# A change to a kernel

A Trainium2 kernel in raw Bass. Each change is traced through the code before it is run; then its result is given, and at the end why.

## The inputs

The reference program's inputs, by name, type and shape:

~~~text
x: float32 [2, 256, 256]
ctx_1024: float32 [2, 4096, 256]
mask_BxS2_bk0: bool [2, 4096]
mask_BxS2_ik0: int32 [2, 4096]
L0_xattn_Wq: float32 [256, 256]
L0_xattn_bq: float32 [256]
L0_xattn_Wk: float32 [256, 256]
L0_xattn_bk: float32 [256]
L0_xattn_Wv: float32 [256, 256]
L0_xattn_bv: float32 [256]
L0_xattn_Wo: float32 [256, 256]
L0_xattn_bo: float32 [256]
L0_attn_scale1: float32 [256]
L0_attn_scale2: float32 [256]
L0_attn_gamma: float32 [256]
L0_attn_qkv_w: float32 [768, 256]
L0_attn_proj_w: float32 [256, 256]
L0_attn_proj_b: float32 [256]
L0_attn_conv1_w: float32 [512, 256]
L0_attn_conv1_b: float32 [512]
L0_attn_conv2_w: float32 [256, 512]
L0_attn_conv2_b: float32 [256]
L0_ffn_w1_w: float32 [1024, 256]
L0_ffn_w1_s: float32 [1024]
L0_ffn_w2_w: float32 [1024, 256]
L0_ffn_w2_s: float32 [1024]
L0_ffn_h1_w: float32 [1024, 1024]
L0_ffn_h1_s: float32 [1024]
L0_ffn_h2_w: float32 [1024, 1024]
L0_ffn_h2_s: float32 [1024]
L0_ffn_w3_w: float32 [256, 1024]
L0_ffn_w3_s: float32 [256]
L1_xattn_Wq: float32 [256, 256]
L1_xattn_bq: float32 [256]
L1_xattn_Wk: float32 [256, 256]
L1_xattn_bk: float32 [256]
L1_xattn_Wv: float32 [256, 256]
L1_xattn_bv: float32 [256]
L1_attn_Wq: float32 [256, 256]
L1_attn_Wk: float32 [256, 256]
L1_attn_Wv: float32 [256, 256]
L1_attn_gamma: float32 [1]
L1_ffn_gate_w: float32 [8, 256]
L1_ffn_w_gate: float32 [8, 128, 256]
L1_ffn_w_up: float32 [8, 128, 256]
L1_ffn_w_down: float32 [8, 256, 128]
L2_xattn_Wq: float32 [256, 256]
L2_xattn_bq: float32 [256]
L2_xattn_Wk: float32 [256, 256]
L2_xattn_bk: float32 [256]
L2_xattn_Wv: float32 [256, 256]
L2_xattn_bv: float32 [256]
L2_attn_W_k: float32 [256, 256]
L2_attn_W_v: float32 [256, 256]
L2_attn_W_o: float32 [256, 256]
L2_ffn_router_w: float32 [256, 8]
L2_ffn_router_b: float32 [8]
L2_ffn_routed_w1: float32 [8, 256, 128]
L2_ffn_routed_w3: float32 [8, 256, 128]
L2_ffn_routed_w2: float32 [8, 128, 256]
L2_ffn_shared_w1: float32 [2, 256, 128]
L2_ffn_shared_w3: float32 [2, 256, 128]
L2_ffn_shared_w2: float32 [2, 128, 256]
L3_xattn_q_w: float32 [256, 256]
L3_xattn_q_b: float32 [256]
L3_xattn_k_w: float32 [256, 256]
L3_xattn_k_b: float32 [256]
L3_xattn_v_w: float32 [256, 256]
L3_xattn_v_b: float32 [256]
L3_attn_Wq: float32 [256, 256]
L3_attn_Wk: float32 [256, 256]
L3_attn_Wv: float32 [512, 256]
L3_attn_Wg: float32 [512, 256]
L3_attn_Wo: float32 [256, 512]
L3_attn_gnorm_w: float32 [128]
L3_ffn_wq: float32 [256, 256]
L3_ffn_bq: float32 [256]
L3_ffn_wk: float32 [256, 256]
L3_ffn_bk: float32 [256]
L3_ffn_wv: float32 [256, 256]
L3_ffn_bv: float32 [256]
L3_ffn_wo: float32 [256, 256]
L3_ffn_bo: float32 [256]
L3_ffn_ln1_g: float32 [256]
L3_ffn_ln1_b: float32 [256]
L3_ffn_ln2_g: float32 [256]
L3_ffn_ln2_b: float32 [256]
L3_ffn_wr: float32 [256, 8]
L3_ffn_w1: float32 [8, 256, 1024]
L3_ffn_b1: float32 [8, 1024]
L3_ffn_w2: float32 [8, 1024, 256]
L3_ffn_b2: float32 [8, 256]
~~~

## The kernel

This version passes the check below. Parts that the changes do not touch are left out, as marked.

~~~python
import itertools
from contextlib import ExitStack
import numpy as np
import concourse.bass as bass
from concourse import mybir
ALU = mybir.AluOpType
ACT = mybir.ActivationFunctionType
F32 = mybir.dt.float32
BF16 = mybir.dt.bfloat16
U8 = mybir.dt.uint8
I32 = mybir.dt.int32
AX = mybir.AxisListType.X
T = 512
KEYS = 4096
BIG = float(2 ** 30)
MINUS2 = float(np.array([0xBF80BF80], np.uint32).view(np.float32)[0])
PACK = {
    "c": [("ident", 128), ("triu", 128), ("iota8", 32), ("ones", 128)],
    "s0": [("Wq", 512), ("Wk", 512), ("Wv", 512), ("Wo", 512), ("bq", 2), ("bk", 2), ("bv", 2), ("bo", 256)],
    "s1": [("qkv", 1536), ("proj", 512), ("conv1", 1024), ("conv2", 1024), ("s1", 2), ("s2", 2),
           ("gamma", 256), ("pb", 256), ("c1b", 4), ("c2b", 256), ("bd16", 128)],
    "s2": [("w1", 2048), ("w2", 2048), ("w3", 2048), ("w1s", 8), ("w2s", 8), ("h1s", 8), ("h2s", 8), ("w3s", 256)],
    "s2h": [(f"h{i}", 1024) for i in range(16)],
# ... lines 24 to 27 left out
    "s7": [("Wkp", 1024), ("Wk", 512), ("Wvp", 1024), ("Wo", 1024), ("bd32", 128), ("nsel", 128),
           ("dsel", 128), ("rows", 4)],
# ... lines 30 to 34 left out
    "s11": [("Wq", 1024), ("Wk", 1024), ("Wv", 512), ("Wo", 1024), ("bq", 4), ("bk", 4), ("bv", 256), ("bo", 256),
            ("g1", 2), ("b1n", 2), ("g2", 2), ("b2n", 2), ("wr", 16), ("b1", 64), ("b2", 256), ("dsel", 128),
# ... lines 37 to 39 left out
def places():
    at, where, span = 0, {}, {}
    for stage, entries in PACK.items():
        start = at
        for name, cols in entries:
            where[stage, name] = (at - start, cols)
            at += cols
        span[stage] = (start, at - start)
    return where, span, at
WHERE, SPAN, TOTAL = places()
class Silent:
    def then_inc(self, *a):
        return self
    def op(self, *a, **k):
        return self
    wait_ge = dma_start = matmul = transpose = activation = copy = mul = op
    tensor_scalar = tensor_tensor = tensor_copy = tensor_reduce = reciprocal = op
    memset = bn_stats = bn_aggr = scalar_tensor_tensor = op
class Program:
    def __init__(self, name, e, semaphore, at):
        self.name, self.e, self.semaphore, self.at = name, e, semaphore, at
        self.count, self.seen, self.latest = {}, {}, None
    def inc(self, what, *point, by=1):
        what = f"{self.name}_{what}"
        self.count[what] = self.count.get(what, 0) + by
# ... lines 65 to 70 stand in the diff
        self.at["end", self.name, stage] = self.latest
    def wait_ge(self, *points):
        need = {}
        for p in points:
            if p is None:
                continue
            what, value = self.at.get(p, (None, 0))
            assert what or type(self.e) is Silent, p
            if value > max(self.seen.get(what, 0), need.get(what, 0)):
                need[what] = value
        for what, value in need.items():
            self.seen[what] = value
            self.e.wait_ge(self.semaphore(what), value)
    def wait_last(self):
        what, value = self.latest
# ... lines 86 to 88 left out
class Banks:
    def __init__(self, has):
        self.has, self.busy, self.rings = has, {}, []
    def ring(self, *slots):
        self.rings.append(Ring(self, slots))
        return self.rings[-1]
# ... lines 95 to 100 left out
class Ring:
    def __init__(self, banks, slots):
        self.banks, self.slots, self.i = banks, slots, 0
    def take(self, use, *gone):
        slot = self.slots[self.i % len(self.slots)]
        self.i += 1
        before = [p for b in slot for p in self.banks.busy.get(b, ())]
        for b in slot:
            self.banks.busy[b] = gone
        assert self.banks.has.setdefault(use, slot) == slot, use
        return slot[0], before
def mm(te, o, pairs, first=True, final=True):
    n = len(pairs)
    for k, (l, r) in enumerate(pairs):
        last = te.matmul(o, l, r, start=first and k == 0, stop=final and k == n - 1, skip_group_check=True)
    return last
def mat(a, kt):
    return a.rearrange("p (k o) -> p k o", k=kt)
def tok(i):
    return slice(i * 128, i * 128 + 128)
def up8(a):
    return a.unsqueeze(2).to_broadcast([128, 4, 8])
def perceiver(nc, pack, x_in, ctx_n, ctx_t, mask0, mask1, rows9, out):
    with ExitStack() as ctx:
        def sb(name, shape, dt=F32):
            return ctx.enter_context(nc.sbuf_tensor(name, shape, dt))
        PS = ctx.enter_context(nc.psum_tensor("PS", [128, 8, 512], F32))
# ... lines 128 to 130 left out
        H = sb("H", [128, 4, 256])
        HT = sb("HT", [128, 2, 512])
        CST = sb("CST", [128, SPAN["c"][1]])
        SM = sb("SM", [128, 1200])
        AR = sb("AR", [128, 15640])
        CNf = CN[:].rearrange("p a b -> p (a b)")
        CTf = CT[:].rearrange("p a b -> p (a b)")
        Hf = H[:].rearrange("p a b -> p (a b)")
        named, at, has = {}, {}, {}
# ... lines 140 to 143 left out
        def view(base, off, *shape):
            n = int(np.prod(shape))
            a = base[:, off:off + n]
            if len(shape) == 2:
                a = a.rearrange("p (a b) -> p a b", b=shape[1])
            if len(shape) == 3:
                a = a.rearrange("p (a b c) -> p a b c", b=shape[1], c=shape[2])
            if len(shape) == 4:
                a = a.rearrange("p (a b c d) -> p a b c d", b=shape[1], c=shape[2], d=shape[3])
            return a
# ... lines 154 to 156 left out
        def sm(*shape):
            n = int(np.prod(shape))
            a = view(SM, sm_at[0], *shape)
            sm_at[0] += n
            assert sm_at[0] < 1150
            return a
        def placed(stage, base, off, first=None, end=None):
            names = [name for name, _ in PACK[stage]]
            a = names.index(first) if first else 0
            b = names.index(end) if end else len(names)
            lo = WHERE[stage, names[a]][0]
            hi = WHERE[stage, names[b]][0] if b < len(names) else SPAN[stage][1]
# ... lines 169 to 172 left out
            start = SPAN[stage][0]
            return got, (base[:, off:off + hi - lo], pack[:, start + lo:start + hi])
# ... lines 175 to 178 left out
        banks = Banks(has)
        PB = banks.ring((0,), (1,), (2,), (3,), (4,), (5,))
        def bank(*use):
            return PS[:, banks.of(*use)[0], :]
        KEEP = CST[:, 0:256].bitcast(BF16)
        def keep_pe(pe, n, *name, b=None):
# ... lines 185 to 187 left out
            for _ in range(n):
# ... lines 189 to 196 left out
        def warm(ac, func):
            ac.wait_ge(("one",), ("warmed", warmed[0] - 1) if warmed[0] else None)
            ac.e.activation(one, one, func).then_inc(*ac.inc("warm", "warmed", warmed[0]))
            warmed[0] += 1
        def end_act(ac, stage):
            warm(ac, ACT.Sqrt)
            ac.end(stage)
        def norm_dve(dv, s, src, dst, mv, rs, *points, name="h", scale=1.0, eps=1e-5):
            ve = dv.e
            dv.wait_ge(*points)
            ve.tensor_scalar(rs, mv[:, :, 1], scale, eps, ALU.mult, ALU.add).then_inc(*dv.inc("norm", name + "_var", s))
            dv.wait_ge((name + "_var", s))
            ve.reciprocal(rs, rs).then_inc(*dv.inc("norm", name + "_inv", s))
            for i in range(4):
                dv.wait_ge((name + "_rs", s))
                ve.tensor_scalar(dst[:, i, :], src[:, i, :], mv[:, i, 0:1], rs[:, i:i + 1], ALU.subtract,
                                 ALU.mult).then_inc(*dv.inc("norm", name, s, i))
        def stats_dve(dv, s, src, st, mv, i, name, *points):
            dv.wait_ge(*points)
            dv.e.bn_stats(st[:, i, :], src[:, i, :]).then_inc(*dv.inc("norm", name + "_st", s, i))
            dv.wait_ge((name + "_st", s, i))
            dv.e.bn_aggr(mv[:, i, :], st[:, i, :]).then_inc(*dv.inc("norm", name + "_mv", s, i))
        def norm_act(ac, s, rs, name="h"):
# ... lines 220 to 225 left out
        def rms_act(ac, s, name, src, junk, ss, rs, *points):
            for i in range(4):
                ac.wait_ge(*points[i])
                ac.e.activation(junk[:, i, :], src[:, i, :], ACT.Square, accum_out=ss[:, i:i + 1]).then_inc(
# ... lines 230 to 232 left out
        def rms_dve(dv, s, name, src, dst, ss, rs):
# ... lines 234 to 238 left out
            for i in range(4):
                dv.wait_ge((name + "_rs", s))
                ve.tensor_scalar(dst[:, i, :], src[:, i, :], rs[:, i:i + 1], None, ALU.mult).then_inc(
                    *dv.inc("norm", name, s, i))
        def turn_pe(pe, s, name, src, rows, gone):
            for i in range(4):
                b, before = PB.take((name, s, i), *gone(i))
                pe.wait_ge(*before, (rows, s, i), ("cst",))
                pe.e.transpose(PS[:, b, 0:128], src[:, i, 0:128], ident)
                pe.e.transpose(PS[:, b, 128:256], src[:, i, 128:256], ident).then_inc(
                    *pe.inc("turned", name + "_ps", s, i))
        def turn_out(pr, s, name, dst, which):
            for i in range(which, 4, 2):
                pr.wait_ge((name + "_ps", s, i))
                copy = pr.e.copy if which else pr.e.tensor_copy
                copy(dst[:, :, tok(i)], bank(name, s, i)[:, 0:256].rearrange("p (k t) -> p k t", k=2)).then_inc(
# ... lines 255 to 257 left out
        def add_row_pool(pl, s, row, *points):
            for i in range(4):
                pl.wait_ge(*points)
                pl.e.tensor_tensor(X[:, i, :], X[:, i, :], row, ALU.add).then_inc(*pl.inc("row", "row", s, i))
        def add_x_dve(dv, s, i, use, *points):
            dv.wait_ge(*points)
# ... lines 264 to 292 left out
        def job_halves(kind, n):
            if kind == "k":
                b2, m, c = KEY_JOBS[n]
                s0 = b2 * KEYS + c * 512
# ... lines 297 to 300 left out
        def job_half_pe(pe, ring, kind, n, half):
            cols, pairs, first, final = job_halves(kind, n)[half]
# ... lines 303 to 314 left out
        def job_act(ac, kind, n):
# ... lines 316 to 321 left out
            else:
# ... lines 323 to 325 left out
                ac.e.copy(v[:, :, :, 0:16], ps.rearrange("p (y h r) -> p y h r", y=2, r=16)).then_inc(
# ... lines 327 to 330 left out
        def job_pool(pl, kind, n):
# ... lines 332 to 338 left out
            ge.tensor_tensor(r, r, p[:, 0, :], ALU.subtract).then_inc(*pl.inc("split", "rest", 9, n))
# ... lines 340 to 342 left out
            ge.tensor_tensor(p[:, 2, :], r, p[:, 1, :], ALU.subtract).then_inc(*pl.inc("split", "p2", 9, n))
# ... lines 344 to 351 left out
        def jobs_pool(pl, place, *points):
            for kind, n in JOBS[place]:
                if kind == "k":
                    pl.wait_ge(*points)
                job_pool(pl, kind, n)
        def job_sp(sp, kind, n):
            if kind == "k":
                b2, m, c = KEY_JOBS[n]
                sp.wait_ge(("p2", 9, n))
                sp.e.dma_start(kd9[:, b2, m * 128:m * 128 + 128, c * 512:c * 512 + 512].rearrange("s p t -> p s t"),
                               KP9[n % 2]).then_inc(*sp.lands(f"k_out{n % 2}", "stored", kind, n))
# ... lines 363 to 375 left out
        def begin_act(ac, s, rs, name="h"):
# ... lines 377 to 414 left out
        def xattn(s, W, scale, places, masked):
# ... lines 416 to 421 left out
            OT, CX = HT, Hf.rearrange("p (k t) -> p k t", k=2)
# ... lines 423 to 427 left out
            def pe_part(pe):
# ... lines 429 to 471 left out
                src, Wf, ready = OT, Wv, [("ot", s, i) for i in range(4)]
                if project:
# ... lines 474 to 478 left out
                    src, Wf, ready = CX, mat(W["Wo"], 2), [("cx", s, m) for m in range(2)]
                for i in range(4):
                    b, before = PB.take(("y", s, i), ("x", s, i))
                    pe.wait_ge(*before, *ready)
                    mm(te, PS[:, b, 0:256], [(src[:, kt, tok(i)], Wf[:, kt, :]) for kt in range(2)]).then_inc(
# ... lines 484 to 554 left out
            def act_part(ac):
                ae = ac.e
# ... lines 557 to 564 left out
                for m in range(2):
                    ac.wait_ge(("q2_ps", s, m), ("qt", s, 0), ("qt", s, 1))
                    ae.copy(QN[:, m, :], bank("q2", s, m)).then_inc(*ac.inc("proj", "qn", s, m))
                for what, i, c in xattn_steps():
# ... lines 569 to 572 left out
                    if what == "exps":
                        o = S[i % 2][:, c * 1024:c * 1024 + 1024]
                        ac.wait_ge(("nb", s, i))
                        ae.activation(o, o, ACT.Exp, bias=nb[:, i:i + 1], accum_out=rs[:, i, c:c + 1]).then_inc(
                            *ac.inc("exp", "e", s, i, c))
                    if what == "turn" and c % 2 == 1:
                        ac.wait_ge(("pt_ps", s, i, c), mix_before(i, c), ("q2_ps", s, 1))
                        ae.copy(PT[(i * 8 + c) % 4], bank("pt", s, i, c)).then_inc(*ac.inc("turn", "pt", s, i, c))
# ... lines 581 to 599 left out
        def sync_0(sp):
            se = sp.e
            se.dma_start(*cst_load).then_inc(*sp.lands("cst", "cst"))
            se.dma_start(X[:], x_in.rearrange("b (i p) d -> p (b i) d", p=128)).then_inc(*sp.lands("x_in", "x_in"))
            se.dma_start(*w0_load).then_inc(*sp.lands("w0", "w", 0))
            for b in range(2):
                se.dma_start(MW[b], mask0[b:b + 1, :].partition_broadcast(128)).then_inc(*sp.lands(f"mu{b}", "mu", b))
                for q in range(4 * b, 4 * b + 4):
                    se.dma_start(CT[:, :, q * 1024:q * 1024 + 1024], ctx_t[:, :, q * 1024:q * 1024 + 1024]).then_inc(
# ... lines 609 to 611 left out
            se.dma_start(*w9_load).then_inc(*sp.lands("w9", "w", 9))
            se.dma_start(MI9.rearrange("p (b t) -> p b t", b=2), mask1.rearrange("b (p t) -> p b t", p=128)).then_inc(
# ... lines 614 to 616 left out
            se.dma_start(*qkv_load).then_inc(*sp.lands("w1", "w", 1))
            sp.wait_ge(("bound", 1, 7))
            se.dma_start(*s1_load).then_inc(*sp.lands("w1b", "wb", 1))
# ... lines 620 to 641 left out
        w1 = [("w", 1), ("wb", 1)]
        bm = [(b, m) for b in range(2) for m in range(2)]
        def pe_1(pe):
# ... lines 645 to 649 left out
            for m in range(2):
                b, before = PB.take(("q", 1, m), ("qsq", 1, m))
                pe.wait_ge(*before, *zt, *w1)
# ... lines 653 to 666 left out
            for b2, m in bm:
                q = QF1[:, m, b2 * 256:b2 * 256 + 256]
                b, before = PB.take(("at", 1, b2, m), ("at", 1, b2, m))
                pe.wait_ge(*before, ("km", 1, b2, m), ("ks", 1, b2, m), ("q", 1, 0), ("q", 1, 1))
# ... lines 671 to 674 left out
            for i in range(4):
# ... lines 676 to 678 left out
                pe.wait_ge(*before, ("at", 1, i // 2, 0), ("at", 1, i // 2, 1))
# ... lines 680 to 695 left out
        def dve_1(dv):
            ve = dv.e
            after(dv, 1)
            norm_dve(dv, 1, X, Z1, xmv, s1_rs[1], *x_norm(1), name="z", scale=256.0, eps=0.0)
            def scaled(name, col):
                for i in range(4):
                    for kt in range(2):
                        dv.wait_ge((name + "_ps", 1, i), *w1)
# ... lines 704 to 710 left out
            for b2, m in bm:
# ... lines 712 to 718 left out
                ve.tensor_scalar(KS1[:, b2, m, :], W1["bd16"], c, None, ALU.mult).then_inc(
                    *dv.inc("mixed", "ks", 1, b2, m))
            for b2, m in bm:
                ps, t = bank("at", 1, b2, m), tmp1[:, b2, m * 256:m * 256 + 256]
# ... lines 723 to 727 left out
                ve.tensor_tensor(OT1[:, m, b2 * 256:b2 * 256 + 256], ps[:, 0:256], t, ALU.mult).then_inc(
                    *dv.inc("mixed", "at", 1, b2, m))
# ... lines 730 to 734 left out
                ve.tensor_tensor(y, y, HB1[:, i, :], ALU.add).then_inc(*dv.inc("proj", "yh", 1, i))
# ... lines 736 to 746 left out
        def act_1(ac):
            ae = ac.e
            begin_act(ac, 1, s1_rs[1], "z")
            norm_act(ac, 1, s1_rs[0])
            warm(ac, ACT.Exp)
            jobs_act(ac, JOBS["t1"])
            for m in range(2):
                ac.wait_ge(("q_ps", 1, m))
                ae.activation(QF1[:, m, :], bank("q", 1, m), ACT.Square).then_inc(*ac.inc("square", "qsq", 1, m))
                ac.wait_ge(("qsq", 1, m))
                ae.activation(QF1[:, m, :], QF1[:, m, :], ACT.Exp, scale=-0.5).then_inc(*ac.inc("exp", "q", 1, m))
            for i in range(4):
                ac.wait_ge(("kv_ps", 1, i))
                ae.activation(KV1[:, i, 0:256], bank("kv", 1, i)[:, 0:256], ACT.Square).then_inc(
                    *ac.inc("square", "ksq", 1, i))
                ac.wait_ge(("ksq", 1, i))
                ae.activation(KV1[:, i, 0:256], KV1[:, i, 0:256], ACT.Exp, scale=-0.5).then_inc(*ac.inc("exp", "k", 1, i))
            warm(ac, ACT.Sqrt)
# ... lines 765 to 767 left out
            warm(ac, ACT.Gelu)
            jobs_act(ac, JOBS["t1b"])
            for m in range(4):
                ac.wait_ge(("hd_ps", 1, m), *[("at", 1, b2, m2) for b2, m2 in bm])
                ae.activation(HD1[:, m, :], bank("hd", 1, m), ACT.Gelu, bias=W1["c1b"][:, m:m + 1]).then_inc(
                    *ac.inc("gelu", "hd", 1, m))
            end_act(ac, 1)
        def pool_1(pl):
            ge = pl.e
            pl.wait_ge(*w1)
            ge.tensor_tensor(W1["pb"], W1["pb"], W1["gamma"], ALU.mult).then_inc(*pl.inc("row", "pbg", 1))
            ge.tensor_tensor(W1["c2b"], W1["c2b"], W1["gamma"], ALU.mult).then_inc(*pl.inc("row", "c2g", 1))
            for i in range(4):
                pl.wait_ge(("h", 1, i), ("pbg", 1))
                ge.tensor_tensor(HB1[:, i, :], H[:, i, :], W1["pb"], ALU.add).then_inc(*pl.inc("row", "hb", 1, i))
            jobs_pool(pl, "b1", *[("zt", 1, i, 1) for i in range(4)])
            jobs_pool(pl, "t1")
            for i in range(4):
                pl.wait_ge(("yh", 1, i), *[("z2", 1, j) for j in range(4)])
                ge.tensor_tensor(Y1[:, i, :], Y1[:, i, :], X[:, i, :], ALU.add).then_inc(*pl.inc("row", "xy", 1, i))
            for i in range(4):
                pl.wait_ge(("xy", 1, i), ("c2g", 1))
                ge.tensor_tensor(Y1[:, i, :], Y1[:, i, :], W1["c2b"], ALU.add).then_inc(*pl.inc("row", "xyb", 1, i))
            jobs_pool(pl, "t1b")
# ... lines 792 to 809 stand in the diff
                    *pe.inc("proj", "g_ps", 2, m))
                b, before = PB.take(("u", 2, m), ("h0", 2, m))
# ... lines 812 to 830 stand in the diff
            ve = dv.e
# ... lines 832 to 842 stand in the diff
                    *dv.inc("proj", "y", 2, i))
                dv.wait_ge(("y", 2, i))
                ve.tensor_tensor(X[:, i, :], X[:, i, :], H[:, i, :], ALU.add).then_inc(*dv.inc("x", "x", 2, i))
                x_done(dv, 2, i, ("x", 2, i))
            dv.end(2)
        def act_2(ac):
            ae = ac.e
            begin_act(ac, 2, s2_rs)
# ... lines 851 to 868 stand in the diff
            pl.end(2)
        W3, w3_load = placed("s3", AR, 4096)
        def sync_2(sp):
            se = sp.e
# ... lines 873 to 893 stand in the diff
        def sync_3(sp):
            jobs_sp(sp, "b3", "t3")
            load_context(sp, 3, 1)
            sp.wait_ge(("pt_ps", 3, 2, 7))
            sp.e.dma_start(*w4_load).then_inc(*sp.lands("w4", "w", 4))
            load_context(sp, 6, 0)
        sm_begin()
        s4_rs = sm(4)
        FT4, GT4 = view(AR, 0, 2, 512), view(AR, 1024, 2, 512)
        HV4 = view(AR, 2048, 4, 256)
        P4, PT4 = view(AR, 3072, 4, 256), view(AR, 4096, 4, 256)
        mx4, nb4, sum4, ri4 = sm(4), sm(4), sm(4), sm(4)
        fg4 = [("f", 0), ("f", 1), ("g", 0), ("g", 1)]
        def pe_4(pe):
# ... lines 908 to 911 left out
            for n, m in fg4:
                w = mat(W4["Wq" if n == "f" else "Wk"], 2)
# ... lines 914 to 917 left out
            for i in range(4):
                b, before = PB.take(("v", 4, i), ("v", 4, i))
                pe.wait_ge(*before)
                mm(te, PS[:, b, 0:256], [(HT[:, kt, tok(i)], mat(W4["Wv"], 2)[:, kt, :]) for kt in range(2)]).then_inc(
# ... lines 922 to 934 left out
        def evict_4(pr, which):
            copy = pr.e.copy if which else pr.e.tensor_copy
            for n, m in fg4[which::2]:
                pr.wait_ge((n + "_ps", 4, m))
                copy((FT4 if n == "f" else GT4)[:, m, :], bank(n, 4, m)).then_inc(*pr.inc("proj", n, 4, m))
            for i in range(which, 4, 2):
                pr.wait_ge(("v_ps", 4, i))
                copy(HV4[:, i, :], bank("v", 4, i)[:, 0:256]).then_inc(*pr.inc("proj", "v", 4, i))
        def turned_4(pr, which):
            copy = pr.e.copy if which else pr.e.tensor_copy
            for i in range(which, 4, 2):
                pr.wait_ge(("pt_ps", 4, i))
                copy(PT4[:, i, :], bank("pt", 4, i)[:, 0:256]).then_inc(*pr.inc("turn", "pt", 4, i))
# ... lines 948 to 971 left out
        def act_4(ac):
            begin_act(ac, 4, s4_rs)
            warm(ac, ACT.Exp)
# ... lines 975 to 990 left out
        def sync_4(sp):
            after(sp, 4)
            sp.e.dma_start(*w5_load).then_inc(*sp.lands("w5", "w", 5))
            jobs_sp(sp, "b4", "t4")
        def first_of_max_dve(dv, s, name, src, top, w, m, oh, *points):
            ve = dv.e
            dv.wait_ge(*points)
            ve.tensor_reduce(top, src, AX, ALU.max).then_inc(*dv.inc("route", name + "_top", s))
            dv.wait_ge((name + "_top", s))
            ve.tensor_tensor(w, src, up8(top), ALU.is_equal).then_inc(*dv.inc("route", name + "_eq", s))
# ... lines 1001 to 1013 left out
        def logits_dve(dv, s, lg, row=None):
# ... lines 1015 to 1027 left out
        def rows8_dve(dv, s, dst):
            dv.wait_ge(("rt_ps", s))
            dv.e.tensor_copy(dst, PS[0:8, banks.of("rt", s)[0], :]).then_inc(*dv.inc("route", "rt", s))
        ACC = [PS[:, 6 + i // 2, (i % 2) * 256:(i % 2) * 256 + 256] for i in range(4)]
        def experts(s, W, n, n_gated, R, RT, work, gate_first):
# ... lines 1033 to 1071 left out
            def dve_part(dv):
                ve = dv.e
                rows8_dve(dv, s, RT)
                for e in range(n):
                    g, h, rb = GB[e % 2], HB[e % 3], RB[e % 2]
                    h_free = ("down", s, e - 3) if e > 2 else None
                    if gate_first:
                        dv.wait_ge(("g_ps", s, e), ("rb", s, e), gate_gone(e - 2) if e > 1 else None)
                        ve.tensor_tensor(g, bank("g", s, e), rb, ALU.mult).then_inc(*dv.inc("expert", "g", s, e))
                        dv.wait_ge(("u_ps", s, e), h_free)
# ... lines 1082 to 1084 left out
                    else:
                        dv.wait_ge(("u_ps", s, e), ("g", s, e), h_free)
# ... lines 1087 to 1096 left out
            def act_part(ac):
                ae = ac.e
                for e in range(n):
                    g, rb = GB[e % 2], RB[e % 2]
                    if e < n_gated:
                        ac.wait_ge(("rb_ps", s, e), row_gone(e - 2) if e > 1 else None)
                        ae.copy(rb, bank("rb", s, e)).then_inc(*ac.inc("expert", "rb", s, e))
                    if gate_first:
                        ac.wait_ge(("g", s, e))
                        ae.activation(g, g, ACT.Silu).then_inc(*ac.inc("expert", "silu", s, e))
                    else:
                        ac.wait_ge(("g_ps", s, e), gate_gone(e - 2) if e > 1 else None)
                        ae.activation(g, bank("g", s, e), ACT.Silu).then_inc(*ac.inc("expert", "g", s, e))
# ... lines 1110 to 1112 left out
        lg5, top5, eq5, m5, oh5 = sm(4, 8), sm(4), sm(4, 8), sm(4), sm(4, 8)
# ... lines 1114 to 1147 left out
        def sync_5(sp):
            after(sp, 5)
            sp.e.dma_start(*w6_load).then_inc(*sp.lands("w6", "w", 6))
# ... lines 1151 to 1153 left out
        def sync_6(sp):
# ... lines 1155 to 1157 left out
            sp.e.dma_start(*w7_load).then_inc(*sp.lands("w7", "w", 7))
        ROWS = (0, 0, 0, 1, 1, 2)
        COLS = (0, 1, 2, 0, 1, 0)
        def split_r_dve(dv, key, x, r, bias, scale, *points):
            dv.wait_ge(*points)
            dv.e.tensor_scalar(r, x, bias, scale, ALU.add, ALU.mult).then_inc(*dv.inc("split", "r", *key))
        def split_p0_act(ac, key, p, r, *points):
            ac.wait_ge(("r", *key), *points)
            ac.e.copy(p, r).then_inc(*ac.inc("split", "p0", *key))
        def split_d_dve(dv, key, p, r):
            dv.wait_ge(("p0", *key))
            dv.e.tensor_tensor(r, r, p, ALU.subtract).then_inc(*dv.inc("split", "rest", *key))
        def split_p1_act(ac, key, p, r):
            ac.wait_ge(("rest", *key))
            ac.e.copy(p, r).then_inc(*ac.inc("split", "p1", *key))
        def split_p2_pool(pl, key, p, r, p1):
            pl.wait_ge(("p1", *key))
            pl.wait_last()
            pl.e.tensor_tensor(p, r, p1, ALU.subtract).then_inc(*pl.inc("split", "p2", *key))
# ... lines 1177 to 1198 left out
        def attention(s, QP, KP, VP, CTX, PT, RC, dsel, scale, ready, out, extra=(None, None), free=None):
# ... lines 1200 to 1246 left out
            def act_part(ac):
                for what, u in attention_steps():
                    b2, g, cols = of_unit(u)
                    if what == "score":
                        for y in range(2):
                            b = banks.of("st", s, u, y)[0]
                            ac.wait_ge(("st_ps", s, u), ("mix", s, u - R) if u >= R else None)
                            ac.e.activation(PT[u % R][:, 2 * y:2 * y + 2, :], PS[:, b:b + 2, :], ACT.Exp,
                                            scale=scale).then_inc(*ac.inc("exp", "e", s, u, y))
# ... lines 1256 to 1274 left out
        def values_dve(dv, s, VP, row=None):
# ... lines 1276 to 1279 left out
                    dv.e.tensor_copy(by_head(VP[:, n, :]), p).then_inc(*dv.inc("proj", "v", s, n))
# ... lines 1281 to 1378 left out
        def sync_7(sp):
            se = sp.e
# ... lines 1381 to 1455 left out
        M_ROWS = [slice(64 * e, 64 * e + 49) for e in range(2)]
        R_ROWS = [slice(64 * e, 64 * e + 50) for e in range(2)]
# ... lines 1458 to 1467 left out
        AHEAD = 10
# ... lines 1469 to 1524 left out
        def pe_9(pe):
# ... lines 1526 to 1531 left out
            def best(g, e, b, y):
                b2, pr, _ = of_pair(g // 8)
# ... lines 1534 to 1537 left out
            def score_bank(p, s, e):
                ring = SR9 if 8 * p + s // 2 + AHEAD < 128 else LR9
# ... lines 1540 to 1542 left out
            def score(p, s, e, b, z, rest):
                _, pr, cols = of_pair(p)
                rows, keys = (R_ROWS[e], KR_9[p % 3]) if rest else (M_ROWS[e], KM9[p % 4])
# ... lines 1546 to 1548 left out
            def best_beside(g, e, p, s):
                b, bs = best_bank(g, e), score_bank(p, s, 1 - e)
                for y in range(2):
                    z = best(g, e, b, y)
                    score(p, s, 1 - e, bs, y, 0)
                    last = score(p, s, 1 - e, bs, y, 1)
# ... lines 1555 to 1601 left out
            for what, n, k in pair_steps():
# ... lines 1603 to 1617 left out
                if what == "mix":
                    p, s = n // 16, n % 16
                    b2, pr, _ = of_pair(p)
# ... lines 1621 to 1627 left out
        def dve_9(dv):
# ... lines 1629 to 1650 left out
            def turn_rows(p):
                _, pr, cols = of_pair(p)
# ... lines 1653 to 1655 left out
                    ve.tensor_copy(QQ9[r, pr, 1, cols], bank("rows", p)[:, 0:128].bitcast(BF16)[r, :]).then_inc(
                        *dv.inc("turn", "mrow", 9, p))
# ... lines 1658 to 1661 left out
            for what, n, k in itertools.chain(start_steps(), pair_steps()):
# ... lines 1663 to 1670 left out
                if what == "finish":
                    b2, pr, _ = of_pair(n)
# ... lines 1673 to 1686 left out
        def act_9(ac):
            ae = ac.e
# ... lines 1689 to 1746 left out
        def fetch_m(sp, p, *points):
            b2, pr, _ = of_pair(p)
# ... lines 1749 to 1758 left out
        def fetch_r(sp, p, *points):
            b2, pr, _ = of_pair(p)
# ... lines 1761 to 1770 left out
        def sync_9(sp):
            se = sp.e
# ... lines 1773 to 1916 left out
        def turned_out_10(pr, which):
            copy = pr.e.copy if which else pr.e.tensor_copy
# ... lines 1919 to 1922 left out
        def act_10(ac):
            ae = ac.e
# ... lines 1925 to 1956 left out
        ER = [view(CTf, 0, 4096), view(CTf, 8192, 4096), view(AR, 11100, 4096), view(CTf, 4096, 4096)]
        def load_expert(sp, e, *points):
            s0 = SPAN["s11e"][0] + e * 4096
# ... lines 1960 to 1994 left out
        B11 = banks.ring((0, 1, 2, 3), (4, 5, 6, 7))
# ... lines 1996 to 2018 left out
        def pe_11(pe):
# ... lines 2020 to 2062 left out
            for n in range(7):
                first = n + 1 if n < 3 else 4 if n == 3 else n + 1
# ... lines 2065 to 2067 left out
            for what, e in expert_steps():
# ... lines 2069 to 2089 left out
                if what == "hidden":
                    w1 = mat(ER[e % 4][:, 0:2048], 2)
# ... lines 2092 to 2097 left out
                if what == "result":
                    w2 = mat(ER[e % 4][:, 2048:4096], 8)
# ... lines 2100 to 2255 left out
        def act_11(ac):
            ae = ac.e
# ... lines 2258 to 2270 left out
            for i in (1, 3):
                for kt in range(2):
                    ac.wait_ge(("ht_ps", "11b", i))
                    ae.activation(HT[:, kt, tok(i)], bank("ht", "11b", i)[:, tok(kt)], ACT.Identity,
                                  scale=W11["g2"][:, kt:kt + 1], bias=W11["b2n"][:, kt:kt + 1]).then_inc(
# ... lines 2276 to 2278 left out
            for what, e in expert_steps():
                p = e % 2
                if what == "dispatch":
                    for kt in range(2):
                        ac.wait_ge(("bt_ps", e), ("hh_ps", e - 2, 1) if e > 1 else ("y_ps", 11, 3))
                        ae.activation(BT11[p][:, kt, :], bank("bt", e)[:, tok(kt)], ACT.Identity,
                                      scale=W11["g2"][:, kt:kt + 1], bias=W11["b2n"][:, kt:kt + 1]).then_inc(
# ... lines 2286 to 2310 left out
        def sync_11(sp):
            se = sp.e
# ... lines 2313 to 2395 left out
        def _(eng):
            sync_program(Program("sp", eng, semaphore, at))
        @block.tensor
        def _(eng):
            tensor_program(Program("pe", eng, semaphore, at))
        @block.vector
        def _(eng):
            vector_program(Program("dve", eng, semaphore, at))
        @block.scalar
        def _(eng):
            scalar_program(Program("act", eng, semaphore, at))
        @block.gpsimd
        def _(eng):
# ... lines 2409 to 2470 left out
def _pack(a):
# ... lines 2472 to 2520 left out
    b2 = np.zeros((128, 256), np.float32)
# ... lines 2522 to 2529 left out
    for stage, entries in PACK.items():
        for name, cols in entries:
            o, _ = WHERE[stage, name]
# ... lines 2533 to 2562 left out
~~~

## The check

Each version is built for the chip and then run in the instruction-level simulator with its race detector on. The run must end, and the outputs must be finite and agree with the reference within bounds. A version can fail by a data race, a semaphore race, a deadlock, NaN or inf, wrong values, a read of memory that it has not written, or a refusal by the build. The simulator fills memory that was never written with NaN and refuses most reads of bytes that still belong to an earlier tile.

## Change 1, to the kernel above

~~~diff
--- before.py
+++ after.py
@@ -65,6 +65,10 @@
         assert self.at.get(point, (what,))[0] == what, point
         self.latest = self.at[point] = (what, self.count[what])
         return self.semaphore(what), by
+    def covers(self, what, points):
+        for p in points:
+            made = self.inc(what, *p, by=int(p == points[0]))
+        return made[0], 1
     def lands(self, what, *point):
         return self.inc(what, *point, by=16)
     def end(self, stage):
@@ -792,18 +796,33 @@
             pl.end(1)
         sm_begin()
         s2_rs = sm(4)
+        WS5, WS2 = sm(4, 128), sm(4, 128)
+        WS1 = view(HT[:].rearrange("p a b -> p (a b)"), 0, 4, 128)
         W2 = {}
         for name, cols in PACK["s2"]:
             W2[name] = AR[:, 8192 + WHERE["s2", name][0]:8192 + WHERE["s2", name][0] + cols]
-        hA2, hB2 = view(AR, 0, 8, 512), view(AR, 4096, 8, 512)
-        w12, w22, w32 = mat(W2["w1"], 2), mat(W2["w2"], 2), mat(W2["w3"], 8)
-        HW2 = [Hf.rearrange("p (a b) -> p a b", b=128)] + [view(AR, 8192 + 1024 * k, 8, 128) for k in range(4)]
+        hA2, hB2 = view(AR, 0, 8, 512), view(AR, 8192, 8, 512)
+        w12, w22, w32 = mat(W2["w1"], 2), mat(W2["w2"], 2), view(AR, 6144, 8, 256)
+        HW2 = [[view(AR, at + 512 * k, 4, 128) for k in range(4)] for at in (6144, 4096)]
+        RS1, RS6, RS7 = view(Hf, 0, 4, 256), view(AR, 12288, 4, 256), view(AR, 13312, 4, 256)
+        UP2 = (0, 4, 1, 5, 2, 6, 3, 7)
+        ST2 = banks.ring(*[(k,) for k in range(8)])
+        def half(l, j):
+            return slice(256 * (j ^ l), 256 * (j ^ l) + 256)
+        def quarters(l, a, k0=0, k1=4):
+            return [a[:, 4 * i + k0:4 * i + k1, half(l, j)] for i in range(2) for j in range(2)]
+        def places_2(l, m):
+            return [(hB2, hA2)[l][:, m + 4 * i, half(l, j)] for i in range(2) for j in range(2)]
+        def rows_2(l, part, ks=range(4)):
+            if l == 0:
+                return [("h0", 2, k + 4 * (part > 20)) for k in ks]
+            return [("h1", {11: 12, 12: 11, 21: 22, 22: 21}[part], k) for k in ks]
         def pe_2(pe):
             te = pe.e
             begin_pe(pe, 2)
             turn_all(pe, 2, "ht", H, "h")
             jobs_pe(pe, "t2")
-            for m in range(8):
+            for m in UP2:
                 b, before = PB.take(("g", 2, m), ("g", 2, m))
                 pe.wait_ge(*before, *ht_all(2), ("w12", m // 2))
                 mm(te, PS[:, b, :], [(w12[:, kt, tok(m)], HT[:, kt, :]) for kt in range(2)]).then_inc(
@@ -812,19 +831,35 @@
                 pe.wait_ge(*before)
                 mm(te, PS[:, b, :], [(w22[:, kt, tok(m)], HT[:, kt, :]) for kt in range(2)]).then_inc(
                     *pe.inc("proj", "u_ps", 2, m))
-            src, dst = hA2, hB2
+            def product(b, weights, rows, first, final):
+                return mm(te, PS[:, b, 0:256], [(weights[:, k, :], rows[:, k, :]) for k in range(4)], first, final)
             for l in range(2):
-                for m in range(8):
-                    b, before = PB.take(("l", 2, l, m), (f"h{l + 1}", 2, m))
-                    pe.wait_ge(*before, ("hw", l * 8 + m), *[(f"h{l}", 2, k) for k in range(8)])
-                    w = HW2[(l * 8 + m) % 5]
-                    mm(te, PS[:, b, :], [(w[:, kt, :], src[:, kt, :]) for kt in range(8)]).then_inc(
-                        *pe.inc("proj", "l_ps", 2, l, m))
-                src, dst = dst, src
+                B11, B12, B21, B22 = quarters(l, (hA2, hB2)[l])
+                for m in range(4):
+                    A11, A12, A21, A22 = HW2[m % 2]
+                    b5, before = ST2.take(("m5", l, m), (f"h{l + 1}", 12, m), ("u", l, m))
+                    pe.wait_ge(*before, ("ws5", l, m), *rows_2(l, 22))
+                    product(b5, WS5, B22, True, False).then_inc(*pe.inc("proj", "m5_ps", l, m))
+                    b2, before = ST2.take(("m2", l, m), (f"h{l + 1}", 21, m), ("t", l, m))
+                    pe.wait_ge(*before, ("ws2", l, m), *rows_2(l, 11))
+                    product(b2, WS2, B11, True, False).then_inc(*pe.inc("proj", "m2_ps", l, m))
+                    b1, before = ST2.take(("m1", l, m), ("c22", l, m))
+                    pe.wait_ge(*before, ("ws1", l, m), *[("rs1", l, k) for k in range(4)])
+                    product(b1, WS1, RS1, True, False).then_inc(*pe.inc("proj", "m1_ps", l, m))
+                    pe.wait_ge(("m25", l, m), *[("rs4", l, k) for k in range(4)])
+                    product(b2, A22, B21, False, True).then_inc(*pe.inc("proj", "c21_ps", l, m))
+                    pe.wait_ge(("m5", l, m), *[("rs3", l, k) for k in range(4)])
+                    product(b5, A11, B12, False, True).then_inc(*pe.inc("proj", "c12_ps", l, m))
+                    pe.wait_ge(("m1", l, m), ("ws6", l, m), *[("rs6", l, k) for k in range(4)])
+                    product(b1, A21, RS6, False, True).then_inc(*pe.inc("proj", "c22_ps", l, m))
+                    b7, before = ST2.take(("m7", l, m), ("c11", l, m))
+                    pe.wait_ge(*before, ("ws7", l, m), *[("rs7", l, k) for k in range(4)])
+                    product(b7, A12, RS7, True, True).then_inc(*pe.inc("proj", "m7_ps", l, m))
             for i in range(4):
                 b, before = PB.take(("y", 2, i), ("y", 2, i))
-                pe.wait_ge(*before, ("w3", 2), *[("h2", 2, k) for k in range(8)])
-                mm(te, PS[:, b, 0:256], [(src[:, m, tok(i)], w32[:, m, :]) for m in range(8)]).then_inc(
+                pe.wait_ge(*before, ("w3", 2), *[("h2", part, k) for part in ((12, 22), (11, 21))[i // 2]
+                                                 for k in range(4)])
+                mm(te, PS[:, b, 0:256], [(hA2[:, m, tok(i)], w32[:, m, :]) for m in range(8)]).then_inc(
                     *pe.inc("proj", "y_ps", 2, i))
             pe.end(2)
         def dve_2(dv):
@@ -832,11 +867,100 @@
             after(dv, 2)
             norm_dve(dv, 2, X, H, xmv, s2_rs, *x_norm(2))
             turn_out(dv, 2, "ht", HT, 0)
-            for m in range(8):
+            def weights_52(l, m):
+                A11, A12, A21, A22 = HW2[m % 2]
+                l0, m0 = (l, m - 1) if m else (0, 3)
+                dv.wait_ge(("hw", l, m, 0), ("m5_ps", l0, m0) if l or m else None)
+                ve.tensor_tensor(WS5, A11, A12, ALU.add).then_inc(*dv.inc("weights", "ws5", l, m))
+                dv.wait_ge(("hw", l, m, 1), ("m2_ps", l0, m0) if l or m else None)
+                ve.tensor_tensor(WS2, A21, A22, ALU.add).then_inc(*dv.inc("weights", "ws2", l, m))
+            def weights_1(l, m):
+                A11, A12, A21, A22 = HW2[m % 2]
+                l0, m0 = (l, m - 1) if m else (0, 3)
+                dv.wait_ge(("hw", l, m, 0), ("hw", l, m, 1), ("m1_ps", l0, m0) if l or m else ("u_ps", 2, 7))
+                ve.tensor_tensor(WS1, A11, A22, ALU.add).then_inc(*dv.inc("weights", "ws1", l, m))
+            def weights_67(l, m):
+                A11, A12, A21, A22 = HW2[m % 2]
+                dv.wait_ge(("ws5", l, m), ("ws2", l, m))
+                ve.tensor_tensor(A21, A21, A11, ALU.subtract).then_inc(*dv.inc("weights", "ws6", l, m))
+                ve.tensor_tensor(A12, A12, A22, ALU.subtract).then_inc(*dv.inc("weights", "ws7", l, m))
+            def sums_1(l, k0, k1):
+                B11, _, _, B22 = quarters(l, (hA2, hB2)[l], k0, k1)
+                dv.wait_ge(*rows_2(l, 11, range(k0, k1)), *rows_2(l, 22, range(k0, k1)), ("m1_ps", 0, 3) if l else None)
+                ve.tensor_tensor(RS1[:, k0:k1, :], B11, B22, ALU.add).then_inc(
+                    *dv.covers("rows", [("rs1", l, k) for k in range(k0, k1)]))
+            def sums_67(l, k0, k1):
+                B11, B12, B21, B22 = quarters(l, (hA2, hB2)[l], k0, k1)
+                dv.wait_ge(*[p for part in (11, 12) for p in rows_2(l, part, range(k0, k1))],
+                           ("c22_ps", 0, 3) if l else None)
+                ve.tensor_tensor(RS6[:, k0:k1, :], B11, B12, ALU.add).then_inc(
+                    *dv.covers("rows", [("rs6", l, k) for k in range(k0, k1)]))
+                dv.wait_ge(*[p for part in (21, 22) for p in rows_2(l, part, range(k0, k1))],
+                           ("m7_ps", 0, 3) if l else None)
+                ve.tensor_tensor(RS7[:, k0:k1, :], B21, B22, ALU.add).then_inc(
+                    *dv.covers("rows", [("rs7", l, k) for k in range(k0, k1)]))
+            def difference_4(l, k0, k1):
+                B11, _, B21, _ = quarters(l, (hA2, hB2)[l], k0, k1)
+                dv.wait_ge(("rs7", l, k0))
+                ve.tensor_tensor(B21, B21, B11, ALU.subtract).then_inc(
+                    *dv.covers("rows", [("rs4", l, k) for k in range(k0, k1)]))
+            def difference_3(l, k0, k1):
+                _, B12, _, B22 = quarters(l, (hA2, hB2)[l], k0, k1)
+                dv.wait_ge(("rs6", l, k0))
+                ve.tensor_tensor(B12, B12, B22, ALU.subtract).then_inc(
+                    *dv.covers("rows", [("rs3", l, k) for k in range(k0, k1)]))
+            for m in UP2:
                 dv.wait_ge(("g", 2, m), ("u_ps", 2, m), ("w2s", 2))
                 ve.scalar_tensor_tensor(out=hA2[:, m, :], in0=bank("u", 2, m), scalar=W2["w2s"][:, m:m + 1],
-                                        in1=hB2[:, m, :], op0=ALU.mult, op1=ALU.mult).then_inc(
+                                        in1=hA2[:, m, :], op0=ALU.mult, op1=ALU.mult).then_inc(
                     *dv.inc("proj", "h0", 2, m))
+                if m >= 4:
+                    sums_1(0, m - 4, m - 3)
+                    sums_67(0, m - 4, m - 3)
+                    difference_4(0, m - 4, m - 3)
+                    difference_3(0, m - 4, m - 3)
+                if m == 6:
+                    weights_52(0, 0)
+                    weights_67(0, 0)
+            weights_1(0, 0)
+            for l in range(2):
+                for m in range(4):
+                    last = l == 1 and m == 3
+                    c11, c12, c21, c22 = places_2(l, m)
+                    if l == 1 and m == 0:
+                        sums_67(1, 0, 3)
+                        difference_4(1, 0, 3)
+                    dv.wait_ge(("m2_ps", l, m), ("m5", l, m))
+                    ve.tensor_tensor(c12, bank("m2", l, m)[:, 0:256], c12, ALU.add).then_inc(
+                        *dv.inc("hidden", "m25", l, m))
+                    if l == 1 and m == 0:
+                        sums_67(1, 3, 4)
+                        difference_4(1, 3, 4)
+                        difference_3(1, 3, 4)
+                        difference_3(1, 0, 3)
+                    dv.wait_ge(("m1_ps", l, m), ("m25", l, m))
+                    ve.tensor_tensor(c11, bank("m1", l, m)[:, 0:256], c12, ALU.subtract).then_inc(
+                        *dv.inc("hidden", "m1", l, m))
+                    dv.wait_ge(("c21_ps", l, m), ("m1", l, m))
+                    ve.tensor_tensor(c11, bank("m2", l, m)[:, 0:256], c11, ALU.add).then_inc(
+                        *dv.inc("hidden", "t", l, m))
+                    if not last:
+                        weights_52(*((l, m + 1) if m < 3 else (1, 0)))
+                    dv.wait_ge(("c12_ps", l, m))
+                    ve.tensor_tensor(c22, bank("m5", l, m)[:, 0:256], c12, ALU.subtract).then_inc(
+                        *dv.inc("hidden", "u", l, m))
+                    if not last:
+                        weights_1(*((l, m + 1) if m < 3 else (1, 0)))
+                    dv.wait_ge(("c22_ps", l, m), ("u", l, m))
+                    ve.tensor_tensor(c22, bank("m1", l, m)[:, 0:256], c22, ALU.add).then_inc(
+                        *dv.inc("hidden", "c22", l, m))
+                    if l == 0 and m == 3:
+                        sums_1(1, 0, 4)
+                    if not last:
+                        weights_67(*((l, m + 1) if m < 3 else (1, 0)))
+                    dv.wait_ge(("m7_ps", l, m), ("t", l, m))
+                    ve.tensor_tensor(c11, bank("m7", l, m)[:, 0:256], c11, ALU.add).then_inc(
+                        *dv.inc("hidden", "c11", l, m))
             for i in range(4):
                 dv.wait_ge(("y_ps", 2, i))
                 ve.tensor_tensor(H[:, i, :], bank("y", 2, i)[:, 0:256], W2["w3s"], ALU.mult).then_inc(
@@ -851,18 +975,29 @@
             warm(ac, ACT.Silu)
             turn_out(ac, 2, "ht", HT, 1)
             jobs_act(ac, JOBS["t2"])
-            for m in range(8):
+            for m in UP2:
                 ac.wait_ge(("g_ps", 2, m), ("w2s", 2))
-                ae.activation(hB2[:, m, :], bank("g", 2, m), ACT.Silu, scale=W2["w1s"][:, m:m + 1]).then_inc(
+                ae.activation(hA2[:, m, :], bank("g", 2, m), ACT.Silu, scale=W2["w1s"][:, m:m + 1]).then_inc(
                     *ac.inc("gelu", "g", 2, m))
-            dst = hB2
+            warm(ac, ACT.Gelu)
             for l in range(2):
-                for m in range(8):
-                    ac.wait_ge(("l_ps", 2, l, m), *[(f"h{l}", 2, k) for k in range(8)])
-                    ae.activation(dst[:, m, :], bank("l", 2, l, m), ACT.Gelu,
-                                  scale=W2["h1s" if l == 0 else "h2s"][:, m:m + 1]).then_inc(
-                        *ac.inc("gelu", f"h{l + 1}", 2, m))
-                dst = hA2
+                for m in range(4):
+                    c11, c12, c21, c22 = places_2(l, m)
+                    scale = W2["h1s" if l == 0 else "h2s"]
+                    ac.wait_ge(("m5_ps", l, m))
+                    ae.copy(c12, bank("m5", l, m)[:, 0:256]).then_inc(*ac.inc("gelu", "m5", l, m))
+                    ac.wait_ge(("c21_ps", l, m))
+                    ae.activation(c21, bank("m2", l, m)[:, 0:256], ACT.Gelu, scale=scale[:, m + 4:m + 5]).then_inc(
+                        *ac.inc("gelu", f"h{l + 1}", 21, m))
+                    ac.wait_ge(("c12_ps", l, m), ("u", l, m))
+                    ae.activation(c12, bank("m5", l, m)[:, 0:256], ACT.Gelu, scale=scale[:, m:m + 1]).then_inc(
+                        *ac.inc("gelu", f"h{l + 1}", 12, m))
+                    ac.wait_ge(("c22", l, m))
+                    ae.activation(c22, c22, ACT.Gelu, scale=scale[:, m + 4:m + 5]).then_inc(
+                        *ac.inc("gelu", f"h{l + 1}", 22, m))
+                    ac.wait_ge(("c11", l, m))
+                    ae.activation(c11, c11, ACT.Gelu, scale=scale[:, m:m + 1]).then_inc(
+                        *ac.inc("gelu", f"h{l + 1}", 11, m))
             end_act(ac, 2)
         def pool_2(pl):
             jobs_pool(pl, "b2", *ht_all(2))
@@ -873,21 +1008,24 @@
             s0 = SPAN["s2"][0]
             after(sp, 2)
             src, dst = pack[:, s0:s0 + 4096].rearrange("p (a b) -> p a b", a=4), view(AR, 8192, 4, 1024)
-            for q in range(4):
+            for q in (0, 2, 1, 3):
                 se.dma_start(dst[:, :, 256 * q:256 * q + 256], src[:, :, 256 * q:256 * q + 256]).then_inc(
                     *sp.lands(f"w12_{q}", "w12", q))
                 if q == 0:
                     se.dma_start(AR[:, 14336:8192 + SPAN["s2"][1]], pack[:, s0 + 6144:s0 + SPAN["s2"][1]]).then_inc(
                         *sp.lands("w2s", "w2s", 2))
-            se.dma_start(AR[:, 12288:14336], pack[:, s0 + 4096:s0 + 6144]).then_inc(*sp.lands("w23", "w3", 2))
             jobs_sp(sp, "b2", "t2")
-            for n in range(16):
-                sp.wait_ge(("ht_ps", 2, 3) if n == 0 else ("u_ps", 2, 7) if n < 5 else
-                           ("l_ps", 2, (n - 5) // 8, (n - 5) % 8))
-                s0 = SPAN["s2h"][0] + n * 1024
-                se.dma_start(HW2[n % 5].rearrange("p a b -> p (a b)"), pack[:, s0:s0 + 1024]).then_inc(
-                    *sp.lands(f"hw{n % 5}", "hw", n))
-            sp.wait_ge(("l_ps", 2, 1, 7))
+            for n in range(8):
+                l, m = n // 4, n % 4
+                if n > 1:
+                    sp.wait_ge(("m7_ps", (n - 2) // 4, (n - 2) % 4))
+                for i in range(2):
+                    at = SPAN["s2h"][0] + (8 * l + m + 4 * i) * 1024
+                    se.dma_start(AR[:, (6144, 4096)[m % 2] + 1024 * i:(6144, 4096)[m % 2] + 1024 * i + 1024],
+                                 pack[:, at:at + 1024]).then_inc(*sp.lands(f"hw{m % 2}{i}", "hw", l, m, i))
+            sp.wait_ge(("m7_ps", 1, 2))
+            se.dma_start(AR[:, 6144:8192], pack[:, s0 + 4096:s0 + 6144]).then_inc(*sp.lands("w23", "w3", 2))
+            sp.wait_ge(("m7_ps", 1, 3))
             se.dma_start(*w3_load).then_inc(*sp.lands("w3", "w", 3))
         xattn_3 = xattn(3, W3, 1.0, (5906, 10002, 0), False)
         W4, w4_load = placed("s4", AR, 5906)
~~~

### Trace

1. Hunks in order.
   - `covers`: one increment named by several points.
   - Stage-2 layout: `WS5`/`WS2` in SM, `WS1` in HT, `hA2` at AR 0, `hB2` at 8192, `w32` at 6144, `HW2` slots at 6144 and 4096, `RS1` in H, `RS6`/`RS7` at 12288/13312, plus ring `ST2` over banks 0-7.
   - PE: order `UP2`, then seven products per m.
   - DVE: weight sums, row sums, differences and combinations.
   - ACT: Silu into `hA2`, an m5 copy, four Gelus per m.
   - SP: w12 order, two `hw` DMAs per m, late `w3` load.

2. Is the algebra right? M5=(A11+A12)B22, M2=(A21+A22)B11, M1=(A11+A22)(B11+B22).
   - Bank b2 adds A22(B21-B11), giving C21. Bank b5 adds A11(B12-B22), giving C12. Bank b1 adds (A21-A11)(B11+B12). Bank b7 holds (A12-A22)(B21+B22).
   - DVE: c12=M2+M5, c11=M1-M2-M5, then +C21 and +M7, which is C11. c22=C12-(M2+M5)=M3-M2, then +M1+M6, which is C22.
   - These are Strassen's identities and every sign agrees.

3. Are the quarters placed right? For l=0 output C12 goes to `hB2` columns 256:512. For l=1 `half(1,0)` is 256:512, so B11 is the old C12, and `rows_2(1,11)` names `("h1",12,k)`. Likewise 12 maps to 11, 21 to 22 and 22 to 21. At the end c12 and c22 lie in columns 0:256, and y for i=0,1 waits on parts (12, 22). The swap is consistent.

4. Does `covers` count right? For k 0..2 the increments are 1, 0, 0. All three points hold the same count and the instruction gets `made[0], 1`. Correct.

5. AR spans: `hA2` 0-4096, slots 4096-8192, `hB2` 8192-12288 over w1/w2, RS6/RS7 12288-14336, scales from 14336.
   - Who first overwrites w1/w2? The ACT copy of c12, after `("m5_ps",0,0)`. PE issues that after u_ps 7, and matmuls complete in order.
   - `w3` no longer lands at 12288, so RS6 and RS7 are free of it.
   - SM takes 4+1024=1028 columns against 1150; the body of `sm_begin` is left out.

6. WS1 lies on HT. Its first write waits on `("u_ps",2,7)`, the last entry of `UP2`, so no later product reads HT. RS1 lies on H, whose transposes precede the up projections. h0 follows u_ps, and `sums_1` waits on h0, so that order is carried.

7. Weight slots. n=0 fills 6144, n=1 fills 4096, n=2 waits on m7_ps(0,0). That product is the last reader of slot 0, and PE had already waited on ws1, ws6 and ws7, so DVE has finished there too. n=7 waits on m7_ps(1,1). `w3` at 6144 waits on m7_ps(1,2), the last user of slot 0. The stage-3 load at 4096 waits on m7_ps(1,3). Each `hw` semaphore has one DMA in flight. What `after(sp, 2)` covers is left out.

8. In-place weights: ws6 writes A21, which ws2 read; ws7 writes A12, which ws5 read. `dv.wait_ge(("ws5", l, m), ("ws2", l, m))` precedes both. WS1 uses A11 and A22, which never change. Rewrites of WS5, WS2 and WS1 wait on the preceding m5_ps, m2_ps and m1_ps; for (1,0) that is (0,3).

9. Row sums. At m=4 in `UP2`, h0 of 0 and 4 exist. RS6 and RS7 are formed before B21 and B12 are changed, with waits on rs7 and rs6. For l=1, RS1 waits on m1_ps(0,3), RS6 on c22_ps(0,3), RS7 on m7_ps(0,3). The split 0..2, then 3 fills all four k.

10. Deadlock at the layer change? DVE at (0,3) calls `sums_1(1,0,4)`, needing h1 parts 12 and 21. ACT gives these after c21_ps, c12_ps and u(0,3), all earlier on DVE. Next `sums_67(1,0,3)` needs parts 11 and 22 of k≤2, done. PE m5 and m2 of (1,0) need parts 21 and 12, done. DVE issues m25(1,0), then k=3; ACT has done `("h1",11,3)` before its m5 copy of (1,0). PE then gets rs4 and rs3. No cycle appears.

11. PSUM walk: m=0 takes banks 0,1,2,3 for m5,m2,m1,m7; m=1 takes 4-7; m=2 returns to 0-3. The 32 takes wrap evenly. Resumed groups have start False and are alone in their banks, so their written bits survive. PE resumes b2 after m25, b5 after the ACT copy, b1 after DVE m1. The release points name every last reader.

12. Two readers of one bank? For b5, ACT's second read waits on `("u", l, m)`. For b2, DVE `t` waits on c21_ps and m1, while ACT's Gelu waits only on `("c21_ps", l, m)`. Nothing printed orders these two reads. The Trainium skill's PSUM page says a ScalarE read with a VectorE read in one bank and quadrant collides on silicon. Neither access changes a byte, so this is a data race only if the detector counts two reads; the printed text does not settle that.

13. DVE chains: m25 waits on m2_ps and the ACT copy, m1 on m25, t on m1, c22 on u, c11 on t. ACT overwrites c12 after u, which also follows DVE m1's read. In l=1 the outputs go to `hA2`, whose layer-0 PE readers precede m5_ps(1,0). Each `tensor_tensor` has at most one PSUM input, so the operands are legal.

14. Up projections: w12 parts load 0,2,1,3 and PE waits by m//2 (m=0→0, 4→2, 2→1, 6→3). ACT writes `hA2` and DVE multiplies in place after `("g",2,m)`. Sound.

15. Does fp32 precision suffer? Products are subtracted and recombined, which enlarges rounding somewhat. Later routing picks maxima, so a close tie could flip, but the growth over two layers is small.

16. Weighing: waits, spans and algebra close. The riskiest new access is the in-place change of B21 and B12, closed by the waits on rs7 and rs6. The only open fault is the unordered pair of reads of bank m2, possible only if read-read counts as a conflict; rounding comes next. The forecast is a pass, with B as the main alternative.

Verdict before the run: it passes the check (chance of passing: 69 in 100).

### Result

The version failed with a data race.

~~~text
PsumBankConflict: PSUM bank conflict (core 0): DVE READ(PS) and the earlier Activation READ(PS) both use PSUM bank 1, partitions 0-31, and nothing orders them: the earlier instruction is Activation instruction #97 and engine DVE is only synchronized with Activation instructions through #96.
Prior Instruction I-12181 : ACT Activation wait:S[pe_proj]>=49 out=[dt.float32@AR_set+10240:[[15640, 128], [1, 256]]] in=[dt.float32@PS_set+512:[[4096, 128], [1, 256]], 0, dt.float32@AR_set+14356:[[15640, 128], [1, 1]], 0] func=ActivationFunctionType.Gelu  update:S[act_gelu]++1
Current Instruction I-9603 : DVE TensorTensor wait:S[dve_hidden]>=2 out=[dt.float32@AR_set+8192:[[15640, 128], [1, 256]]] in=[dt.float32@PS_set+512:[[4096, 128], [1, 256]], dt.float32@AR_set+8192:[[15640, 128], [1, 256]]] op=AluOpType.add  update:S[dve_hidden]++1
~~~

## Trying a fix

Step 12 found this pair: ACT's Gelu (I-12181) and DVE's `t` add (I-9603) both read bank 1, the m2 bank. DVE knows ACT only through #96; the Gelu is #97. A repair must order them; waiting on `t` in ACT mirrors b5's wait on `u`.

~~~diff
--- before.py
+++ after.py
@@ -987,5 +987,5 @@
                     ac.wait_ge(("m5_ps", l, m))
                     ae.copy(c12, bank("m5", l, m)[:, 0:256]).then_inc(*ac.inc("gelu", "m5", l, m))
-                    ac.wait_ge(("c21_ps", l, m))
+                    ac.wait_ge(("c21_ps", l, m), ("t", l, m))
                     ae.activation(c21, bank("m2", l, m)[:, 0:256], ACT.Gelu, scale=scale[:, m + 4:m + 5]).then_inc(
                         *ac.inc("gelu", f"h{l + 1}", 21, m))
~~~

ACT now reads bank m2 only after DVE's `t` has finished. Before `t`, DVE needs from ACT only the m5 copy and, at (1,0), layer-0 Gelus, all issued earlier, so no cycle appears. Bank m5 is already ordered by the copy, c12 and `u`; m1 and m7 have DVE readers only. No count or space changes. A fault behind this one, in left-out code or in rounding, is the remaining risk. Chance of passing: 86 in 100.

The patched version passed the check.

The run confirms that the Gelu's wait on `t` ends the conflict and closes no cycle; nothing was run on a chip. It is a cure, giving up the overlap of that Gelu with DVE's reads up to `t`. No other printed product bank needs mending. The forecast's "only the m5 copy and, at (1,0), layer-0 Gelus" omits the Silu results: DVE's h0 products wait on `("g", 2, m)`. It also leaves out the waits through PE: from m=2 on, the bank takes for m5 and m2 wait on the Gelus of parts 12 and 21 from two steps before. All of these are issued earlier, so the absence of a cycle stands.

## Why change 1 failed

Unordered accesses by two engines to one PSUM bank and quadrant conflict, reads against reads included: the message and the Trainium skill's PSUM page agree. Before the change each layer bank `("l", 2, l, m)` had one reader, ACT's Gelu, so no such pair existed. A chip would be harmed if the reads overlap: the page gives status 1004 and mostly wrong data for colliding readers. No run on a chip shows it.

The trace in hindsight. Step 12 found the exact pair, then let it go: "Neither access changes a byte, so this is a data race only if the detector counts two reads; the printed text does not settle that." The check's text names data races without saying whether two reads count, but the PSUM page, which the step itself cites, counts ScalarE-read with VectorE-read as a collision and says colliding readers mostly get wrong data. That was reason enough to treat the pair as a fault. The assumption was that reads are harmless unless bytes change.

The neighbouring bank showed the contrast: for m5, the step noted ACT's wait on `("u", l, m)`, and for m2 the like wait was missing. Step 16 then ranked the finding as merely possible and forecast a pass. Its statement that the waits close was false, since this order was missing.

Step 11's release points do cover reuse of a bank by PE, but they say nothing about two readers within one use. The rounding worry of steps 15 and 16 remains in the patched version, within the check's bounds.

To carry over. When a change lets two engines access one PSUM bank in the same quadrant, look for a wait, or a chain of waits, that orders the two accesses. Two reads, by ScalarE and VectorE, count as a collision too, and a shared wait on the matmul before them does not order one against the other.
